# A change to a kernel

A Trainium2 kernel in raw Bass. Each change is traced through the code before it is run; then its result is given, and at the end why.

## The inputs

From the reference program:

~~~python
kernel_name = 'mk_dlrm_tower_d1_rec_r8_2e50d0'
~~~

The reference program's inputs, by name, type and shape:

~~~text
dense_ctx: float32 [2048, 16]
ids: int32 [2048, 27]
tbl_0: float32 [1250, 128]
tbl_1: float32 [12500, 128]
tbl_2: float32 [1000, 128]
tbl_3: float32 [1000, 128]
tbl_4: float32 [1250, 128]
tbl_5: float32 [1250, 128]
tbl_6: float32 [1000, 128]
tbl_7: float32 [1000, 128]
tbl_8: float32 [1000, 128]
tbl_9: float32 [125000, 128]
tbl_10: float32 [12500, 128]
tbl_11: float32 [12500, 128]
tbl_12: float32 [1000, 128]
tbl_13: float32 [12500, 128]
tbl_14: float32 [1250, 128]
tbl_15: float32 [12500, 128]
tbl_16: float32 [1000, 128]
tbl_17: float32 [1250, 128]
tbl_18: float32 [1250, 128]
tbl_19: float32 [1000, 128]
tbl_20: float32 [12500, 128]
tbl_21: float32 [1250, 128]
tbl_22: float32 [1000, 128]
tbl_23: float32 [12500, 128]
tbl_24: float32 [1000, 128]
tbl_25: float32 [12500, 128]
tbl_26: float32 [1000, 128]
W_top1: float32 [367, 512]
b_top1: float32 [512]
W_top2: float32 [512, 256]
b_top2: float32 [256]
W_top3: float32 [256, 1]
~~~

## The kernel

This version passes the check below.

~~~python
import concourse.bass as bass
from concourse import mybir
from contextlib import ExitStack
P = 128
BATCH, D = 2048, 128
FEATURES = 27
DENSE = 16
ONEHOT = [2, 3, 6, 7, 8, 12, 16, 19, 22, 24, 26]
GATHERED = [f for f in range(FEATURES) if f not in ONEHOT]
NG, NO = len(GATHERED), len(ONEHOT)
DMA_RING = 4096
BLK = 256
BLOCKS = BATCH // BLK
TILES = BLK // P
NT = BATCH // P
QUAD = 4
NQ = BLK // QUAD
PAD = P // QUAD
VOCAB = 1000
CHUNKS = 8
VP = VOCAB // CHUNKS
PART = 2
PARTS = CHUNKS // PART
MASK_RING = 5
FIRST_RING = MASK_RING + 4
FIRST_PARTS = NO * PARTS
IDB_RING = 3
GROUP = 4
NGR = NG // GROUP
SLOTS = GATHERED + ONEHOT
SLOT = FEATURES
RING = 5
PAIRS = (NO + 1) // 2
def lookup(b, f):
    return NO * b + f
def pair(b, v):
    return PAIRS * b + v
def mask_slot(n):
    return n % FIRST_RING if n < FIRST_PARTS else (n - FIRST_PARTS) % MASK_RING
def mask_before(n):
    return max((m + 1 for m in range(n) if mask_slot(m) == mask_slot(n)), default=0)
def group(t, g):
    return NGR * t + g
UNIT_Q = 8
UNITS = NQ // UNIT_Q
UNITS_TILE = UNITS // TILES
H1, H2 = 512, 256
M1, M2 = H1 // P, H2 // P
MLP_STEPS = M1 + M2 + 1
MLP_FREED = M2 + 1
STRIDE = FEATURES + 1
KMAX = 13
I_CHUNKS = [(0, 9), (9, 18), (18, 26)]
DENSE_HALF = DENSE // 2
DENSE_AT = 9 * KMAX
FAR_AT = 8 * KMAX
BIAS_AT = FAR_AT + 13
K_ROWS = [DENSE_AT + DENSE_HALF, DENSE_AT + DENSE_HALF, BIAS_AT + 1]
PARTS_UNTIL = [6, 12, 18, 24, 29, 34, 39, NO * PARTS]
SPLIT_Z_AT, LAYER1_AT, SPLIT_H1_AT, LAYER2_AT, LAYER3_AT = 3, (3, 4, 5, 6), (5, 7), 7, 0
LATE_LAYER2_AT, LATE_LAYER3_AT = 1, 2
LATE_LAYER1_AT = 5
LOAD_Z_AT = 1
GROUPS_AT = {0: 0, 1: 1, 2: 2, 3: 3}
FIRST_GROUPS_AT = {1: 0, 2: 1, 4: 2, 6: 3}
def unit_parts(u):
    return [(k // PARTS, k % PARTS) for k in range(PARTS_UNTIL[u - 1] if u > 0 else 0, PARTS_UNTIL[u])]
def build(nc, ids_gather, ids_onehot, dense, tables, w1, b1, w2, b2, w3, y):
    f32, f32r, i32 = mybir.dt.float32, mybir.dt.float32r, mybir.dt.int32
    ALU = mybir.AluOpType
    ACT = mybir.ActivationFunctionType
    dots_dram = nc.dram_tensor("dots_dram", (BLOCKS, P, FEATURES * NQ), f32).ap()
    with ExitStack() as ctx:
        def sb(name, shape, dt):
            return ctx.enter_context(nc.sbuf_tensor(name, shape, dt))
        def pb(name, shape):
            return ctx.enter_context(nc.psum_tensor(name, shape, f32))
        def sem(name):
            return ctx.enter_context(nc.semaphore(name))
        tab_hi = sb("tab_hi", [P, NO, CHUNKS, D], f32r)
        tab_lo = sb("tab_lo", [P, NO, CHUNKS, D], f32r)
        emb = sb("emb", [P, 2, BLK * SLOT], f32)
        rows = sb("rows", [P, RING, GROUP, D], f32)
        idx = sb("idx", [P, NG * NT], i32)
        idb = sb("idb", [P, IDB_RING, BLK], i32)
        mask = sb("mask", [P, MASK_RING, PART, BLK], f32r)
        dots = sb("dots", [P, 2, FEATURES * NQ], f32)
        zT = sb("zT", [P, 3, BLK], f32)
        z_hi = sb("z_hi", [P, 3, BLK], f32r)
        z_lo = sb("z_lo", [P, 3, BLK], f32r)
        w1_hi = sb("w1_hi", [P, 3, H1], f32r)
        w1_lo = sb("w1_lo", [P, 3, H1], f32r)
        w2_hi = sb("w2_hi", [P, M1, H2], f32r)
        w2_lo = sb("w2_lo", [P, M1, H2], f32r)
        w3_sb = sb("w3_sb", [P, M2], f32)
        b2_sb = sb("b2_sb", [P, M2], f32)
        h1_hi = sb("h1_hi", [P, M1, BLK], f32r)
        h1_lo = sb("h1_lo", [P, M1, BLK], f32r)
        h2 = sb("h2", [P, M2, BLK], f32)
        ident = sb("ident", [P, P], f32)
        cmp_i = sb("cmp_i", [P, CHUNKS], i32)
        cmp = sb("cmp", [P, CHUNKS], f32)
        STAGES = 6
        staged = [emb[0:VP, 1, k * CHUNKS * D:(k + 1) * CHUNKS * D] for k in range(STAGES)]
        first_idb = [dots[:, f // STAGES, f % STAGES * BLK:(f % STAGES + 1) * BLK].bitcast(i32) for f in range(NO)]
        masks_at = ([mask[:, k] for k in range(MASK_RING)]
                    + [x[:, 2 * k:2 * k + 2, :] for x in (h1_hi, h1_lo) for k in range(M1 // 2)])
        w1_staged = dots[:, 1, 0:3 * H1].rearrange("p (c n) -> p c n", c=3)
        w2_staged = [zT[:, c, :] for c in range(3)] + [h2[:, 0, :]]
        samples = [emb[:, k, :].rearrange("p (b s) -> p b s", s=SLOT) for k in range(2)]
        Y_ROWS, Y_COLS = PAD * (QUAD - 1) + 1, BLK // QUAD
        tile_ps = pb("tile_ps", [P, 2, 512])
        onehot_ps = pb("onehot_ps", [P, 2, 512])
        dots_ps = pb("dots_ps", [P, 2, 512])
        mlp_ps = pb("mlp_ps", [P, 2, 512])
        idx_in = sem("idx_in")
        table_in = [sem(f"table_in{f}") for f in range(NO)]
        first_idb_in = [sem(f"first_idb_in{f}") for f in range(NO)]
        idb_in = [sem(f"idb_in{k}") for k in range(IDB_RING)]
        w1_in = sem("w1_in")
        weights_in = sem("weights_in")
        gathered = [sem(f"gathered{k}") for k in range(RING)]
        ident_zeroed = sem("ident_zeroed")
        ident_ready = sem("ident_ready")
        cmp_iota = sem("cmp_iota")
        cmp_ready = sem("cmp_ready")
        hi_ready = sem("hi_ready")
        lo_ready = sem("lo_ready")
        dots_ps_zero = sem("dots_ps_zero")
        mask_ready = sem("mask_ready")
        mask_used = sem("mask_used")
        tile_ps_full = sem("tile_ps_full")
        tile_ps_empty = sem("tile_ps_empty")
        onehot_ps_empty = sem("onehot_ps_empty")
        dots_ps_full = sem("dots_ps_full")
        dots_ps_empty = sem("dots_ps_empty")
        mlp_ps_full = sem("mlp_ps_full")
        mlp_ps_empty = sem("mlp_ps_empty")
        dots_out = [sem(f"dots_out{k}") for k in range(2)]
        last_out = [sem(f"last_out{q}") for q in range(TILES)]
        z_in = [sem(f"z_in{c}") for c in range(3)]
        late_z_in = [sem(f"late_z_in{c}") for c in range(3)]
        late_dense_in = sem("late_dense_in")
        last_z_in = [sem(f"last_z_in{c}") for c in range(3)]
        dense_in = sem("dense_in")
        z_hi_ready = sem("z_hi_ready")
        z_split = sem("z_split")
        w1_hi_ready = sem("w1_hi_ready")
        w1_lo_ready = sem("w1_lo_ready")
        w2_hi_ready = sem("w2_hi_ready")
        w2_lo_ready = sem("w2_lo_ready")
        ones_ready = sem("ones_ready")
        h1_hi_ready = sem("h1_hi_ready")
        h1_split = sem("h1_split")
        relu2_half_done = sem("relu2_half_done")
        y_out = sem("y_out")
        block = ctx.enter_context(nc.Block())
        LAST = BLOCKS - 1
        LAST_HALF = FEATURES * NQ // TILES
        def dots_store(b, at, src, ng, s):
            dst = bass.AP(dots_dram.tensor, b * P * FEATURES * NQ + at + s * ng,
                          [[FEATURES * QUAD * ng, FEATURES], [QUAD * ng, FEATURES], [1, ng]])
            return dst, src[PAD * s:PAD * s + FEATURES, :].rearrange("p (j g) -> p j g", g=ng)
        def z_loads(b, at, cols, ng):
            row, first = QUAD * ng, b * P * FEATURES * NQ + at
            for c, (a, z) in enumerate(I_CHUNKS):
                yield c, zT[0:(z - a) * KMAX, c, cols], bass.AP(
                    dots_dram.tensor, first + (STRIDE * a + 1) * row,
                    [[row, KMAX], [STRIDE * row, z - a], [1, row]])
            yield 2, zT[FAR_AT:FAR_AT + 13, 2, cols], bass.AP(
                dots_dram.tensor, first + (KMAX + 1) * row, [[STRIDE * row, 13], [1, row]])
        def z_loads_tile(q):
            return z_loads(LAST, q * P * LAST_HALF, slice(q * P, (q + 1) * P), NQ // TILES)
        def dense_load(b):
            return (zT[DENSE_AT:DENSE_AT + DENSE_HALF, 0:2, :],
                    dense[:, b * BLK:(b + 1) * BLK].rearrange("(c p) x -> p c x", c=2))
        last_quarters = [ps[:, i, 0:BLK] for ps in (tile_ps, onehot_ps) for i in range(2)]
        def y_ps(b):
            return dots_ps if b == LAST - 1 else mlp_ps
        def hidden2(b):
            return h2 if b < LAST else zT
        def y_at(b):
            return h2[0:Y_ROWS, 0, 0:Y_COLS] if b < LAST else zT[0:Y_ROWS, 2, 0:Y_COLS]
        @block.sync
        def _(sp):
            def load_idb(b, f):
                n = lookup(b - 1, f)
                if n >= IDB_RING:
                    sp.wait_ge(mask_ready, FIRST_PARTS + PARTS * (n - IDB_RING + 1))
                sp.dma_start(idb[:, n % IDB_RING, :],
                             ids_onehot[f:f + 1, b * BLK:(b + 1) * BLK].broadcast_to([P, BLK])
                             ).then_inc(idb_in[n % IDB_RING], 16)
            def load_first_idb(f):
                sp.dma_start(first_idb[f], ids_onehot[f:f + 1, 0:BLK].broadcast_to([P, BLK])
                             ).then_inc(first_idb_in[f], 16)
            def load_table(f):
                if f >= STAGES:
                    sp.wait_ge(lo_ready, f - STAGES + 1)
                for a, z in ((0, 112), (112, VP)):
                    sp.dma_start(staged[f % STAGES][a:z, :],
                                 tables[ONEHOT[f]].rearrange("(p c) d -> p (c d)", c=CHUNKS)[a:z, :]
                                 ).then_inc(table_in[f], 16)
            def load_weights():
                sp.wait_ge(mask_ready, FIRST_PARTS)
                row = 0
                for c, rows_in in enumerate(K_ROWS[:2] + [BIAS_AT]):
                    sp.dma_start(w1_staged[0:rows_in, c, :], w1[row:row + rows_in, :]).then_inc(w1_in, 16)
                    row += rows_in
                sp.dma_start(w1_staged[BIAS_AT:BIAS_AT + 1, 2, :], b1).then_inc(w1_in, 16)
                for c in range(M1):
                    sp.dma_start(w2_staged[c], w2[c * P:(c + 1) * P, :]).then_inc(weights_in, 16)
                sp.dma_start(w3_sb[:, :], w3).then_inc(weights_in, 16)
                sp.dma_start(b2_sb[:, :], b2).then_inc(weights_in, 16)
            def load_dense(b):
                if b == 0:
                    sp.wait_ge(ones_ready, 1)
                else:
                    sp.wait_ge(z_split, 3 * b)
                sp.dma_start(*dense_load(b)).then_inc(dense_in, 16)
            def store_dots(b, at, src, ng, landed, samples_of_quad=range(QUAD)):
                for s in samples_of_quad:
                    sp.dma_start(*dots_store(b, at, src, ng, s)).then_inc(landed, 16)
            def store_y(b):
                sp.wait_ge(mlp_ps_empty, MLP_FREED * (b + 1) if b < LAST else MLP_FREED * (b + 1) - 1)
                sp.dma_start(y[0:1, b * BLK:(b + 1) * BLK].rearrange("o (q n) -> (o q) n", q=QUAD),
                             h2[0:Y_ROWS:PAD, 0, 0:Y_COLS] if b < LAST else zT[0:Y_ROWS:PAD, 2, 0:Y_COLS]
                             ).then_inc(y_out, 16)
            sp.dma_start(idx[:, :], ids_gather).then_inc(idx_in, 16)
            for f in range(NO):
                load_first_idb(f)
                load_table(f)
            for f in range(IDB_RING):
                load_idb(1, f)
            load_weights()
            for b in range(BLOCKS):
                if b > 0:
                    sp.wait_ge(dots_ps_empty, UNITS * b)
                    store_dots(b - 1, 0, dots[:, (b - 1) % 2, :], NQ, dots_out[(b - 1) % 2], range(QUAD // 2))
                if b < LAST:
                    load_idb(b + 1, IDB_RING)
                if b > 0:
                    store_dots(b - 1, 0, dots[:, (b - 1) % 2, :], NQ, dots_out[(b - 1) % 2],
                               range(QUAD // 2, QUAD))
                    load_dense(b - 1)
                if b < LAST:
                    load_idb(b + 1, IDB_RING + 1)
                if 2 <= b < LAST:
                    store_y(b - 2)
                if b < LAST:
                    for f in range(IDB_RING + 2, NO):
                        load_idb(b + 1, f)
                if b + 2 < BLOCKS:
                    for f in range(IDB_RING):
                        load_idb(b + 2, f)
            sp.wait_ge(dots_out[(LAST - 1) % 2], 16 * QUAD * ((LAST - 1) // 2 + 1))
            for c, dst, src in z_loads(LAST - 1, 0, slice(0, BLK), NQ):
                sp.dma_start(dst, src).then_inc(z_in[c], 16)
            for q in range(TILES):
                sp.wait_ge(dots_ps_empty, UNITS * LAST + UNITS_TILE * (q + 1))
                store_dots(LAST, q * P * LAST_HALF, dots[:, LAST % 2, q * LAST_HALF:(q + 1) * LAST_HALF],
                           NQ // TILES, last_out[q], range(QUAD) if q == 0 else range(QUAD // 2))
                if q == 0:
                    store_y(LAST - 2)
            sp.wait_ge(z_split, 3 * LAST)
            sp.wait_ge(last_out[TILES - 1], 16 * QUAD)
            for c, dst, src in z_loads_tile(TILES - 1):
                if c < 2:
                    sp.dma_start(dst, src).then_inc(last_z_in[c], 16)
            store_y(LAST - 1)
            sp.wait_ge(y_out, 16 * LAST)
            store_y(LAST)
            sp.wait_ge(y_out, 16 * BLOCKS)
        @block.gpsimd
        def _(pool):
            nc.gpsimd.iota(cmp_i[:, :], pattern=[[1, CHUNKS]], base=0, channel_multiplier=CHUNKS
                           ).then_inc(cmp_iota, 1)
            nc.gpsimd.memset(ident[:, :], 0.0).then_inc(ident_zeroed, 1)
            pool.wait_ge(ident_zeroed, 1)
            nc.gpsimd.affine_select(out=ident[:, :], in_=ident[:, :], compare_op=ALU.not_equal, fill=1.0,
                                    base=0, pattern=[[-1, P]], channel_multiplier=1).then_inc(ident_ready, 1)
            pool.wait_ge(ident_ready, 1)
            pool.wait_ge(idx_in, 16)
            for t in range(NT):
                for g in range(NGR):
                    n = group(t, g)
                    if n >= RING:
                        pool.wait_ge(tile_ps_full, n - RING + 1)
                    for i in range(GROUP):
                        feature, at = SLOTS[GROUP * g + i], GROUP * n + i
                        nc.gpsimd.indirect_dma_start(
                            rows[:, n % RING, i, :], None, tables[feature][:, :],
                            bass.IndirectOffsetOnAxis(idx[:, at:at + 1], 0)
                            ).then_inc(gathered[n % RING], 16)
            pool.wait_ge(z_split, 3 * LAST)
            nc.gpsimd.dma_start(*dense_load(LAST)).then_inc(late_dense_in, 16)
            pool.wait_ge(last_out[0], 16 * QUAD)
            for c, dst, src in z_loads_tile(0):
                nc.gpsimd.dma_start(dst, src).then_inc(late_z_in[c], 16)
            pool.wait_ge(last_out[TILES - 1], 16 * QUAD)
            for c, dst, src in z_loads_tile(TILES - 1):
                if c == 2:
                    nc.gpsimd.dma_start(dst, src).then_inc(last_z_in[c], 16)
        @block.scalar
        def _(act):
            def split_hi(f):
                act.wait_ge(table_in[f], 32)
                nc.scalar.copy(tab_hi[0:VP, f, :, :].rearrange("p c d -> p (c d)"), staged[f % STAGES]
                               ).then_inc(hi_ready, 1)
            def empty_onehot(b, v):
                a, z = 2 * v, min(2 * v + 2, NO)
                act.wait_ge(mask_used, PARTS * lookup(b, z))
                nc.scalar.copy(samples[b % 2][:, :, NG + a:NG + z],
                               onehot_ps[:, pair(b, v) % 2, 0:(z - a) * BLK].rearrange(
                                   "p (k b) -> p b k", k=z - a)
                               ).then_inc(onehot_ps_empty, 1)
            def empty_group(t, g):
                b, q, at = t // TILES, t % TILES, GROUP * g
                n = group(t, g)
                act.wait_ge(tile_ps_full, n + 1)
                nc.scalar.copy(samples[b % 2][:, q * P:(q + 1) * P, at:at + GROUP],
                               tile_ps[:, n % 2, :].rearrange("p (k b) -> p b k", k=GROUP)
                               ).then_inc(tile_ps_empty, 1)
            def empty_dots(b, u):
                act.wait_ge(dots_ps_full, UNITS * b + u + 1)
                if u == 0 and b == 1:
                    act.wait_ge(w1_lo_ready, 1)
                if u == 0 and b >= 2:
                    act.wait_ge(dots_out[b % 2], 16 * QUAD * (b // 2))
                if b < LAST:
                    dst = dots[:, b % 2, :].rearrange("p (j g) -> p j g", g=NQ)
                    at = u * UNIT_Q
                else:
                    q = u // UNITS_TILE
                    dst = dots[:, b % 2, :].rearrange("p (q j g) -> p q j g", q=TILES, j=FEATURES)[:, q]
                    at = u % UNITS_TILE * UNIT_Q
                nc.scalar.copy(dst[:, :, at:at + UNIT_Q],
                               dots_ps[:, u % 2, 0:UNIT_Q * FEATURES].rearrange("p (c j) -> p j c", c=UNIT_Q)
                               ).then_inc(dots_ps_empty, 1)
            def load_z(b):
                if b == 0:
                    act.wait_ge(ones_ready, 1)
                else:
                    act.wait_ge(z_split, 3 * b)
                act.wait_ge(dots_out[b % 2], 16 * QUAD * (b // 2 + 1))
                for c, dst, src in z_loads(b, 0, slice(0, BLK), NQ):
                    act.dma_start(dst, src).then_inc(z_in[c], 16)
            def relu1(b, k):
                act.wait_ge(mlp_ps_full, MLP_STEPS * b + 2 * k + 2)
                nc.scalar.activation(h1_hi[:, 2 * k:2 * k + 2, :].rearrange("p m b -> p (m b)"),
                                     mlp_ps[:, k, :], ACT.Relu).then_inc(h1_hi_ready, 1)
            def relu1_quarter(m):
                act.wait_ge(mlp_ps_full, MLP_STEPS * LAST + m)
                nc.scalar.activation(h1_hi[:, m, :], last_quarters[m], ACT.Relu).then_inc(h1_hi_ready, 1)
            def relu2(b):
                if 0 < b < LAST:
                    act.wait_ge(y_out, 16 * b)
                for m in range(M2 if b < LAST else M2 - 1):
                    act.wait_ge(mlp_ps_full, MLP_STEPS * b + M1 + m + 1)
                    nc.scalar.activation(hidden2(b)[:, m, :], mlp_ps[:, m, 0:BLK], ACT.Relu, bias=b2_sb[:, m:m + 1]
                                         ).then_inc(mlp_ps_empty, 1)
            def empty_y(b):
                act.wait_ge(mlp_ps_full, MLP_STEPS * (b + 1) + (M1 if b == LAST - 1 else 0))
                nc.scalar.copy(y_at(b), y_ps(b)[0:Y_ROWS, 0, 0:Y_COLS]).then_inc(mlp_ps_empty, 1)
            def split_w1_hi():
                act.wait_ge(w1_in, 16 * 4)
                for c in range(3):
                    moved = nc.scalar.copy(w1_hi[0:K_ROWS[c], c, :], w1_staged[0:K_ROWS[c], c, :])
                moved.then_inc(w1_hi_ready, 1)
            def split_w2_hi():
                act.wait_ge(weights_in, 16 * (M1 + 2))
                for c in range(M1):
                    moved = nc.scalar.copy(w2_hi[:, c, :], w2_staged[c])
                moved.then_inc(w2_hi_ready, 1)
            split_hi(0)
            split_hi(1)
            for f in range(NO):
                if f + 2 < NO:
                    split_hi(f + 2)
                if f % 2 == 1 or f == NO - 1:
                    empty_onehot(0, f // 2)
                if f in FIRST_GROUPS_AT:
                    empty_group(0, FIRST_GROUPS_AT[f])
            for b in range(BLOCKS):
                for u in range(UNITS):
                    t = TILES * b + u // UNITS_TILE + 1
                    g = GROUPS_AT[u % UNITS_TILE]
                    if t < NT:
                        if t == TILES and g == 0:
                            act.wait_ge(lo_ready, NO)
                        empty_group(t, g)
                    empty_dots(b, u)
                    if b < LAST:
                        for f, h in unit_parts(u):
                            if h == PARTS - 1 and (f % 2 == 1 or f == NO - 1):
                                if b == 0 and f == 1:
                                    act.wait_ge(lo_ready, NO)
                                empty_onehot(b + 1, f // 2)
                    if b == 0 and u == 4:
                        split_w1_hi()
                    if b == 0 and u == 5:
                        split_w2_hi()
                    if 0 < b < LAST and u == LOAD_Z_AT:
                        load_z(b - 1)
                    if 1 < b < LAST and u == LAYER3_AT:
                        empty_y(b - 2)
                    if b == LAST and u == LATE_LAYER2_AT:
                        relu2(b - 2)
                    if b == LAST and u == LATE_LAYER3_AT:
                        empty_y(b - 2)
                    if 0 < b < LAST:
                        for k in range(M1 // 2):
                            if u == LAYER1_AT[2 * k + 1]:
                                relu1(b - 1, k)
                        if u == LAYER2_AT and b < LAST - 1:
                            relu2(b - 1)
            act.wait_ge(dots_ps_empty, UNITS * BLOCKS)
            for s in range(QUAD // 2, QUAD):
                act.dma_start(*dots_store(LAST, (TILES - 1) * P * LAST_HALF, dots[:, LAST % 2, (TILES - 1) * LAST_HALF:],
                                          NQ // TILES, s)).then_inc(last_out[TILES - 1], 16)
            for k in range(M1 // 2):
                relu1(LAST - 1, k)
            relu2(LAST - 1)
            for m in range(M1):
                relu1_quarter(m)
            empty_y(LAST - 1)
            relu2(LAST)
            empty_y(LAST)
        @block.vector
        def _(dve):
            def masks(b, f, h):
                k = lookup(b - 1, f)
                if h == 0 and b == 0:
                    dve.wait_ge(first_idb_in[f], 16)
                if h == 0 and b > 0:
                    dve.wait_ge(idb_in[k % IDB_RING], 16 * (k // IDB_RING + 1))
                ids = first_idb[f] if b == 0 else idb[:, k % IDB_RING, :]
                n = PARTS * lookup(b, f) + h
                if mask_before(n) > 0:
                    dve.wait_ge(mask_used, mask_before(n))
                for c in range(PART):
                    at = h * PART + c
                    made = nc.vector.tensor_scalar(masks_at[mask_slot(n)][0:VP, c, :], ids[0:VP, :],
                                                   cmp[0:VP, at:at + 1], None, ALU.is_equal)
                made.then_inc(mask_ready, 1)
            def split_lo(f):
                dve.wait_ge(hi_ready, f + 1)
                nc.vector.tensor_tensor(
                    tab_lo[0:VP, f, :, :].rearrange("p c d -> p (c d)"), staged[f % STAGES],
                    tab_hi[0:VP, f, :, :].rearrange("p c d -> p (c d)").bitcast(f32),
                    ALU.subtract).then_inc(lo_ready, 1)
            def split_w1_lo():
                dve.wait_ge(w1_hi_ready, 1)
                for c in range(3):
                    made = nc.vector.tensor_tensor(w1_lo[0:K_ROWS[c], c, :], w1_staged[0:K_ROWS[c], c, :],
                                                   w1_hi[0:K_ROWS[c], c, :].bitcast(f32), ALU.subtract)
                made.then_inc(w1_lo_ready, 1)
            def split_w2_lo():
                dve.wait_ge(w2_hi_ready, 1)
                for c in range(M1):
                    made = nc.vector.tensor_tensor(w2_lo[:, c, :], w2_staged[c],
                                                   w2_hi[:, c, :].bitcast(f32), ALU.subtract)
                made.then_inc(w2_lo_ready, 1)
                dve.wait_ge(w2_lo_ready, 1)
                nc.vector.memset(zT[BIAS_AT // 32 * 32:P, 2, :], 1.0).then_inc(ones_ready, 1)
            def split_z(b, c):
                if c == 0:
                    dve.wait_ge(dense_in, 16 * (b + 1))
                dve.wait_ge(z_in[c], (32 if c == 2 else 16) * (b + 1))
                nc.vector.tensor_copy(z_hi[0:K_ROWS[c], c, :], zT[0:K_ROWS[c], c, :]
                                      ).then_inc(z_hi_ready, 1)
                dve.wait_ge(z_hi_ready, 3 * b + c + 1)
                nc.vector.tensor_tensor(z_lo[0:K_ROWS[c], c, :], zT[0:K_ROWS[c], c, :],
                                        z_hi[0:K_ROWS[c], c, :].bitcast(f32), ALU.subtract
                                        ).then_inc(z_split, 1)
            def split_z_tile(q, c):
                if q == 0:
                    if c == 0:
                        dve.wait_ge(late_dense_in, 16)
                    dve.wait_ge(late_z_in[c], 32 if c == 2 else 16)
                else:
                    dve.wait_ge(last_z_in[c], 32 if c == 2 else 16)
                k, cols = K_ROWS[c], slice(q * P, (q + 1) * P)
                nc.vector.tensor_copy(z_hi[0:k, c, cols], zT[0:k, c, cols]).then_inc(z_hi_ready, 1)
                dve.wait_ge(z_hi_ready, 3 * (LAST + q) + c + 1)
                nc.vector.tensor_tensor(z_lo[0:k, c, cols], zT[0:k, c, cols], z_hi[0:k, c, cols].bitcast(f32),
                                        ALU.subtract).then_inc(z_split, 1)
            def split_h1(b, k):
                dve.wait_ge(h1_hi_ready, M1 // 2 * b + k + 1)
                lo, hi = [x[:, 2 * k:2 * k + 2, :].rearrange("p m b -> p (m b)") for x in (h1_lo, h1_hi)]
                nc.vector.scalar_tensor_tensor(lo, mlp_ps[:, k, :], 0.0, hi.bitcast(f32), ALU.max,
                                               ALU.subtract).then_inc(h1_split, 1)
            def split_h1_quarter(m):
                dve.wait_ge(h1_hi_ready, M1 // 2 * LAST + m + 1)
                nc.vector.scalar_tensor_tensor(h1_lo[:, m, :], last_quarters[m], 0.0, h1_hi[:, m, :].bitcast(f32),
                                               ALU.max, ALU.subtract).then_inc(h1_split, 1)
            def relu2_half():
                dve.wait_ge(mlp_ps_full, MLP_STEPS * LAST + M1 + M2)
                nc.vector.tensor_scalar(hidden2(LAST)[:, 1, :], mlp_ps[:, 1, 0:BLK], b2_sb[:, 1:2], 0.0, ALU.add,
                                        ALU.max).then_inc(relu2_half_done, 1)
            dve.wait_ge(cmp_iota, 1)
            nc.vector.tensor_copy(cmp[:, :], cmp_i[:, :]).then_inc(cmp_ready, 1)
            nc.vector.memset(dots_ps[:, :, :], 0.0).then_inc(dots_ps_zero, 1)
            dve.wait_ge(cmp_ready, 1)
            for f in range(NO):
                for h in range(PARTS):
                    masks(0, f, h)
                    if f > 0 and h == PARTS // 2 - 1:
                        split_lo(f - 1)
            split_lo(NO - 1)
            for b in range(BLOCKS):
                for u in range(UNITS):
                    if b < LAST:
                        for i, (f, h) in enumerate(unit_parts(u)):
                            masks(b + 1, f, h)
                            if b > 0 and u == SPLIT_Z_AT and i % 2 == 1:
                                split_z(b - 1, i // 2)
                            if b > 0 and i == 1 and u in SPLIT_H1_AT:
                                split_h1(b - 1, SPLIT_H1_AT.index(u))
                    if b == 0 and u == 4:
                        split_w1_lo()
                    if b == 0 and u == 5:
                        split_w2_lo()
            for c in range(3):
                split_z(LAST - 1, c)
            for k in range(M1 // 2):
                split_h1(LAST - 1, k)
            for q in range(TILES):
                for c in range(3):
                    split_z_tile(q, c)
            for m in range(M1):
                split_h1_quarter(m)
            relu2_half()
        @block.tensor
        def _(pe):
            def onehot(b, f, h):
                n = pair(b, f // 2)
                if f % 2 == 0 and h == 0 and n >= 2:
                    pe.wait_ge(onehot_ps_empty, n - 1)
                if b == 0 and h == 0:
                    pe.wait_ge(lo_ready, f + 1)
                out = onehot_ps[:, n % 2, f % 2 * BLK:(f % 2 + 1) * BLK]
                k = PARTS * lookup(b, f) + h
                pe.wait_ge(mask_ready, k + 1)
                for c in range(PART):
                    at = h * PART + c
                    ones = masks_at[mask_slot(k)][0:VP, c, :]
                    nc.tensor.matmul(out, tab_hi[0:VP, f, at, :], ones, start=(at == 0), stop=False)
                    done = nc.tensor.matmul(out, tab_lo[0:VP, f, at, :], ones,
                                            start=False, stop=(at == CHUNKS - 1))
                done.then_inc(mask_used, 1)
            def tile_group(t, g):
                n = group(t, g)
                if n >= 2:
                    pe.wait_ge(tile_ps_empty, n - 1)
                pe.wait_ge(gathered[n % RING], 16 * GROUP * (n // RING + 1))
                for i in range(GROUP):
                    done = nc.tensor.transpose(tile_ps[:, n % 2, i * P:(i + 1) * P], rows[:, n % RING, i, :],
                                               ident[:, :])
                done.then_inc(tile_ps_full, 1)
            def dot_unit(b, u):
                n = UNITS * b + u
                if n >= 2:
                    pe.wait_ge(dots_ps_empty, n - 1)
                if u % UNITS_TILE == 0:
                    pe.wait_ge(tile_ps_empty, group(TILES * b + u // UNITS_TILE + 1, 0))
                    pe.wait_ge(onehot_ps_empty, pair(b + 1, 0))
                for i in range(UNIT_Q):
                    for s in range(QUAD):
                        sample = samples[b % 2][:, (u * UNIT_Q + i) * QUAD + s, 0:FEATURES]
                        done = nc.tensor.matmul(
                            dots_ps[PAD * s:PAD * s + FEATURES, u % 2, i * FEATURES:(i + 1) * FEATURES],
                            sample, sample, start=True, stop=True)
                done.then_inc(dots_ps_full, 1)
            def product(out, w_hi, w_lo, x_hi, x_lo, first, last):
                nc.tensor.matmul(out, w_hi, x_hi, start=first, stop=False)
                nc.tensor.matmul(out, w_lo, x_hi, start=False, stop=False)
                return nc.tensor.matmul(out, w_hi, x_lo, start=False, stop=last)
            def layer1(b, m):
                if m == 0 and b > 0:
                    pe.wait_ge(mlp_ps_empty, MLP_FREED * b)
                if m == 0 and b == 0:
                    pe.wait_ge(w1_lo_ready, 1)
                for c in range(3):
                    if m == 0:
                        pe.wait_ge(z_split, 3 * b + c + 1)
                    k, cols = K_ROWS[c], slice(m * P, (m + 1) * P)
                    done = product(mlp_ps[:, m // 2, m % 2 * BLK:(m % 2 + 1) * BLK],
                                   w1_hi[0:k, c, cols], w1_lo[0:k, c, cols],
                                   z_hi[0:k, c, :], z_lo[0:k, c, :], c == 0, c == 2)
                done.then_inc(mlp_ps_full, 1)
            def layer2(b):
                if b == 0:
                    pe.wait_ge(w2_lo_ready, 1)
                for m in range(M2):
                    for c in range(M1):
                        if m == 0 and c % 2 == 0:
                            pe.wait_ge(h1_split, M1 // 2 * b + c // 2 + 1)
                        cols = slice(m * P, (m + 1) * P)
                        done = product(mlp_ps[:, m, 0:BLK], w2_hi[:, c, cols], w2_lo[:, c, cols],
                                       h1_hi[:, c, :], h1_lo[:, c, :], c == 0, c == M1 - 1)
                    done.then_inc(mlp_ps_full, 1)
            def layer3(b):
                if b == 0:
                    pe.wait_ge(weights_in, 16 * (M1 + 2))
                pe.wait_ge(mlp_ps_empty, MLP_FREED * b + (M2 if b < LAST else M2 - 1))
                if b == LAST:
                    pe.wait_ge(relu2_half_done, 1)
                if b == LAST - 1:
                    pe.wait_ge(dots_ps_empty, UNITS * BLOCKS)
                for c in range(M2):
                    for q in range(QUAD):
                        if b < LAST:
                            at = q * NQ // QUAD
                            x = hidden2(b)[:, c, 0:BLK].rearrange("p (s g) -> p g s", s=QUAD)[:, at:at + NQ // QUAD, :]
                        else:
                            at = q % 2 * NQ // QUAD
                            x = hidden2(b)[:, c, q // 2 * P:(q // 2 + 1) * P].rearrange(
                                "p (s g) -> p g s", s=QUAD)[:, at:at + NQ // QUAD, :]
                        done = nc.tensor.matmul(y_ps(b)[PAD * q:PAD * q + 1, 0, 0:Y_COLS], w3_sb[:, c:c + 1], x,
                                                start=(c == 0), stop=(c == M2 - 1))
                done.then_inc(mlp_ps_full, 1)
            def last_layer1():
                pe.wait_ge(tile_ps_empty, group(NT, 0))
                for c in range(3):
                    pe.wait_ge(z_split, 3 * (LAST + TILES - 1) + c + 1)
                    for m in range(M1):
                        k, cols = K_ROWS[c], slice(m * P, (m + 1) * P)
                        done = product(last_quarters[m], w1_hi[0:k, c, cols], w1_lo[0:k, c, cols],
                                       z_hi[0:k, c, :], z_lo[0:k, c, :], c == 0, c == 2)
                        if c == 2:
                            done.then_inc(mlp_ps_full, 1)
            def last_layer2():
                pe.wait_ge(mlp_ps_empty, MLP_FREED * (LAST - 1) + M2)
                for c in range(M1):
                    pe.wait_ge(h1_split, M1 // 2 * LAST + c + 1)
                    for m in range(M2):
                        cols = slice(m * P, (m + 1) * P)
                        done = product(mlp_ps[:, m, 0:BLK], w2_hi[:, c, cols], w2_lo[:, c, cols],
                                       h1_hi[:, c, :], h1_lo[:, c, :], c == 0, c == M1 - 1)
                        if c == M1 - 1:
                            done.then_inc(mlp_ps_full, 1)
            pe.wait_ge(ident_ready, 1)
            for f in range(NO):
                for h in range(PARTS):
                    onehot(0, f, h)
                if f in FIRST_GROUPS_AT:
                    tile_group(0, FIRST_GROUPS_AT[f])
            pe.wait_ge(dots_ps_zero, 1)
            for b in range(BLOCKS):
                for u in range(UNITS):
                    t = TILES * b + u // UNITS_TILE + 1
                    if t < NT:
                        tile_group(t, GROUPS_AT[u % UNITS_TILE])
                    dot_unit(b, u)
                    if b < LAST:
                        for f, h in unit_parts(u):
                            onehot(b + 1, f, h)
                    if 1 < b < LAST and u == LAYER3_AT:
                        layer3(b - 2)
                    if b == LAST and u == LATE_LAYER2_AT:
                        layer2(b - 2)
                    if b == LAST and u == LATE_LAYER3_AT:
                        layer3(b - 2)
                    if b == LAST and u == LATE_LAYER1_AT:
                        for m in range(M1 // 2):
                            layer1(b - 1, m)
                    if 0 < b < LAST:
                        if u in LAYER1_AT:
                            layer1(b - 1, LAYER1_AT.index(u))
                        if u == LAYER2_AT and b < LAST - 1:
                            layer2(b - 1)
            for m in range(M1 // 2, M1):
                layer1(LAST - 1, m)
            layer2(LAST - 1)
            last_layer1()
            layer3(LAST - 1)
            last_layer2()
            layer3(LAST)
def pair_column(a, c):
    i, j = min(a, c), max(a, c)
    return j * (j - 1) // 2 + i
def layer1_rows():
    pairs = FEATURES * (FEATURES - 1) // 2
    def pair(row):
        return pair_column(SLOTS[row // FEATURES], SLOTS[row % FEATURES])
    order = []
    for c, (a, z) in enumerate(I_CHUNKS):
        order += [pair(STRIDE * i + k) for k in range(1, KMAX + 1) for i in range(a, z)]
        if c < 2:
            order += [pairs + c * DENSE_HALF + i for i in range(DENSE_HALF)]
    order += [pair(STRIDE * i + KMAX + 1) for i in range(13)]
    return order
def kernel(**inputs):
    import numpy as _np
    import concourse.bacc as _bacc
    from concourse import mybir as _mybir
    from concourse.bass_utils import run_bass_kernel_spmd as _run
    nc = _bacc.Bacc("TRN2", target_bir_lowering=False, num_devices=1,
                    dynamic_dma_scratch_size=DMA_RING)
    ids = _np.asarray(inputs["ids"])
    dense = _np.asarray(inputs["dense_ctx"])
    split = (BLOCKS - 1) * BLK
    arrays = {
        "ids_gather": _np.stack([ids[t * P:(t + 1) * P, f] for t in range(NT) for f in GATHERED], axis=1),
        "ids_onehot": ids[:, ONEHOT].T,
        "dense": _np.concatenate([
            dense[:split].reshape(BLOCKS - 1, NQ, QUAD, DENSE).transpose(3, 0, 2, 1).reshape(DENSE, -1),
            dense[split:].reshape(TILES, NQ // TILES, QUAD, DENSE).transpose(3, 0, 2, 1).reshape(DENSE, -1),
        ], axis=1),
        "w1": _np.asarray(inputs["W_top1"])[layer1_rows(), :],
        "b1": _np.asarray(inputs["b_top1"]).reshape(1, H1),
        "w2": _np.asarray(inputs["W_top2"]),
        "b2": _np.asarray(inputs["b_top2"]).reshape(M2, P).T,
        "w3": _np.asarray(inputs["W_top3"]).reshape(M2, P).T,
    }
    for f in range(FEATURES):
        arrays[f"tbl_{f}"] = _np.asarray(inputs[f"tbl_{f}"])
    arrays = {k: _np.ascontiguousarray(v) for k, v in arrays.items()}
    aps = {k: nc.dram_tensor(k, v.shape, _mybir.dt.from_np(v.dtype), kind="ExternalInput").ap()
           for k, v in arrays.items()}
    y = nc.dram_tensor("y", (1, BATCH), _mybir.dt.float32, kind="ExternalOutput").ap()
    build(nc, aps["ids_gather"], aps["ids_onehot"], aps["dense"], [aps[f"tbl_{f}"] for f in range(FEATURES)],
          aps["w1"], aps["b1"], aps["w2"], aps["b2"], aps["w3"], y)
    r = _run(nc, [arrays], core_ids=[0])
    return r.results[0]["y"].reshape(BATCH, 1)
~~~

## The check

Each version is built for the chip and then run in the instruction-level simulator with its race detector on. The run must end, and the outputs must be finite and agree with the reference within bounds. A version can fail by a data race, a semaphore race, a deadlock, NaN or inf, wrong values, a read of memory that it has not written, or a refusal by the build. The simulator fills memory that was never written with NaN and refuses most reads of bytes that still belong to an earlier tile.

## Change 1, to the kernel above

~~~diff
--- before.py
+++ after.py
@@ -24,6 +24,9 @@
 MASK_RING = 5
 FIRST_RING = MASK_RING + 4
 FIRST_PARTS = NO * PARTS
+ACT_FEATURES = [2, 3, 5, 6, 8, 9, 10]
+ACT_PART = PARTS - 1
+IDS_RING = 4
 IDB_RING = 3
 GROUP = 4
 NGR = NG // GROUP
@@ -39,6 +42,12 @@
     return n % FIRST_RING if n < FIRST_PARTS else (n - FIRST_PARTS) % MASK_RING
 def mask_before(n):
     return max((m + 1 for m in range(n) if mask_slot(m) == mask_slot(n)), default=0)
+def by_act(b, f, h):
+    return b == 0 and h == ACT_PART and f in ACT_FEATURES
+def act_masks(f):
+    return sum(g <= f for g in ACT_FEATURES)
+def dve_masks(n):
+    return n - sum(PARTS * f + ACT_PART < n for f in ACT_FEATURES)
 def group(t, g):
     return NGR * t + g
 UNIT_Q = 8
@@ -102,7 +111,8 @@
         cmp = sb("cmp", [P, CHUNKS], f32)
         STAGES = 6
         staged = [emb[0:VP, 1, k * CHUNKS * D:(k + 1) * CHUNKS * D] for k in range(STAGES)]
-        first_idb = [dots[:, f // STAGES, f % STAGES * BLK:(f % STAGES + 1) * BLK].bitcast(i32) for f in range(NO)]
+        first_ids = h2[0:NO, 1, :].bitcast(i32)
+        first_idf = dots[:, 0, 0:BLK]
         masks_at = ([mask[:, k] for k in range(MASK_RING)]
                     + [x[:, 2 * k:2 * k + 2, :] for x in (h1_hi, h1_lo) for k in range(M1 // 2)])
         w1_staged = dots[:, 1, 0:3 * H1].rearrange("p (c n) -> p c n", c=3)
@@ -115,7 +125,12 @@
         mlp_ps = pb("mlp_ps", [P, 2, 512])
         idx_in = sem("idx_in")
         table_in = [sem(f"table_in{f}") for f in range(NO)]
-        first_idb_in = [sem(f"first_idb_in{f}") for f in range(NO)]
+        first_ids_in = sem("first_ids_in")
+        first_idf_zeroed = sem("first_idf_zeroed")
+        first_idf_ready = sem("first_idf_ready")
+        first_idb_ready = sem("first_idb_ready")
+        act_distance = sem("act_distance")
+        act_mask_ready = sem("act_mask_ready")
         idb_in = [sem(f"idb_in{k}") for k in range(IDB_RING)]
         w1_in = sem("w1_in")
         weights_in = sem("weights_in")
@@ -174,6 +189,7 @@
         def dense_load(b):
             return (zT[DENSE_AT:DENSE_AT + DENSE_HALF, 0:2, :],
                     dense[:, b * BLK:(b + 1) * BLK].rearrange("(c p) x -> p c x", c=2))
+        first_idb = [mlp_ps[:, k // 2, k % 2 * BLK:(k % 2 + 1) * BLK] for k in range(IDS_RING)]
         last_quarters = [ps[:, i, 0:BLK] for ps in (tile_ps, onehot_ps) for i in range(2)]
         def y_ps(b):
             return dots_ps if b == LAST - 1 else mlp_ps
@@ -186,13 +202,10 @@
             def load_idb(b, f):
                 n = lookup(b - 1, f)
                 if n >= IDB_RING:
-                    sp.wait_ge(mask_ready, FIRST_PARTS + PARTS * (n - IDB_RING + 1))
+                    sp.wait_ge(mask_ready, dve_masks(FIRST_PARTS + PARTS * (n - IDB_RING + 1)))
                 sp.dma_start(idb[:, n % IDB_RING, :],
                              ids_onehot[f:f + 1, b * BLK:(b + 1) * BLK].broadcast_to([P, BLK])
                              ).then_inc(idb_in[n % IDB_RING], 16)
-            def load_first_idb(f):
-                sp.dma_start(first_idb[f], ids_onehot[f:f + 1, 0:BLK].broadcast_to([P, BLK])
-                             ).then_inc(first_idb_in[f], 16)
             def load_table(f):
                 if f >= STAGES:
                     sp.wait_ge(lo_ready, f - STAGES + 1)
@@ -201,7 +214,6 @@
                                  tables[ONEHOT[f]].rearrange("(p c) d -> p (c d)", c=CHUNKS)[a:z, :]
                                  ).then_inc(table_in[f], 16)
             def load_weights():
-                sp.wait_ge(mask_ready, FIRST_PARTS)
                 row = 0
                 for c, rows_in in enumerate(K_ROWS[:2] + [BIAS_AT]):
                     sp.dma_start(w1_staged[0:rows_in, c, :], w1[row:row + rows_in, :]).then_inc(w1_in, 16)
@@ -225,9 +237,9 @@
                 sp.dma_start(y[0:1, b * BLK:(b + 1) * BLK].rearrange("o (q n) -> (o q) n", q=QUAD),
                              h2[0:Y_ROWS:PAD, 0, 0:Y_COLS] if b < LAST else zT[0:Y_ROWS:PAD, 2, 0:Y_COLS]
                              ).then_inc(y_out, 16)
+            sp.dma_start(first_ids, ids_onehot[:, 0:BLK]).then_inc(first_ids_in, 16)
             sp.dma_start(idx[:, :], ids_gather).then_inc(idx_in, 16)
             for f in range(NO):
-                load_first_idb(f)
                 load_table(f)
             for f in range(IDB_RING):
                 load_idb(1, f)
@@ -306,6 +318,21 @@
                 act.wait_ge(table_in[f], 32)
                 nc.scalar.copy(tab_hi[0:VP, f, :, :].rearrange("p c d -> p (c d)"), staged[f % STAGES]
                                ).then_inc(hi_ready, 1)
+            def act_mask(f):
+                n = PARTS * f + ACT_PART
+                slot = masks_at[mask_slot(n)][0:VP]
+                act.wait_ge(cmp_ready, 1)
+                act.wait_ge(first_idb_ready, f + 1)
+                if mask_before(n) > 0:
+                    act.wait_ge(mask_used, mask_before(n))
+                for c in range(PART):
+                    at = ACT_PART * PART + c
+                    far = nc.scalar.activation(slot[:, c, :], first_idb[f % IDS_RING][0:VP, :], ACT.Abs,
+                                               bias=cmp[0:VP, at:at + 1], scale=-1.0)
+                far.then_inc(act_distance, 1)
+                act.wait_ge(act_distance, act_masks(f))
+                nc.scalar.activation(slot, slot.bitcast(f32), ACT.Relu, bias=1.0, scale=-1.0
+                                     ).then_inc(act_mask_ready, 1)
             def empty_onehot(b, v):
                 a, z = 2 * v, min(2 * v + 2, NO)
                 act.wait_ge(mask_used, PARTS * lookup(b, z))
@@ -371,15 +398,15 @@
                 for c in range(M1):
                     moved = nc.scalar.copy(w2_hi[:, c, :], w2_staged[c])
                 moved.then_inc(w2_hi_ready, 1)
-            split_hi(0)
-            split_hi(1)
             for f in range(NO):
-                if f + 2 < NO:
-                    split_hi(f + 2)
-                if f % 2 == 1 or f == NO - 1:
-                    empty_onehot(0, f // 2)
-                if f in FIRST_GROUPS_AT:
-                    empty_group(0, FIRST_GROUPS_AT[f])
+                split_hi(f)
+                if f in ACT_FEATURES:
+                    act_mask(f)
+                if f > 0 and f % 2 == 0:
+                    empty_onehot(0, f // 2 - 1)
+                if f - 1 in FIRST_GROUPS_AT:
+                    empty_group(0, FIRST_GROUPS_AT[f - 1])
+            empty_onehot(0, PAIRS - 1)
             for b in range(BLOCKS):
                 for u in range(UNITS):
                     t = TILES * b + u // UNITS_TILE + 1
@@ -430,10 +457,10 @@
             def masks(b, f, h):
                 k = lookup(b - 1, f)
                 if h == 0 and b == 0:
-                    dve.wait_ge(first_idb_in[f], 16)
+                    dve.wait_ge(first_idb_ready, f + 1)
                 if h == 0 and b > 0:
                     dve.wait_ge(idb_in[k % IDB_RING], 16 * (k // IDB_RING + 1))
-                ids = first_idb[f] if b == 0 else idb[:, k % IDB_RING, :]
+                ids = first_idb[f % IDS_RING] if b == 0 else idb[:, k % IDB_RING, :]
                 n = PARTS * lookup(b, f) + h
                 if mask_before(n) > 0:
                     dve.wait_ge(mask_used, mask_before(n))
@@ -497,13 +524,18 @@
                 dve.wait_ge(mlp_ps_full, MLP_STEPS * LAST + M1 + M2)
                 nc.vector.tensor_scalar(hidden2(LAST)[:, 1, :], mlp_ps[:, 1, 0:BLK], b2_sb[:, 1:2], 0.0, ALU.add,
                                         ALU.max).then_inc(relu2_half_done, 1)
+            nc.vector.memset(first_idf, 0.0).then_inc(first_idf_zeroed, 1)
             dve.wait_ge(cmp_iota, 1)
             nc.vector.tensor_copy(cmp[:, :], cmp_i[:, :]).then_inc(cmp_ready, 1)
+            dve.wait_ge(first_idf_zeroed, 1)
+            dve.wait_ge(first_ids_in, 16)
+            nc.vector.tensor_copy(first_idf[0:NO, :], first_ids).then_inc(first_idf_ready, 1)
             nc.vector.memset(dots_ps[:, :, :], 0.0).then_inc(dots_ps_zero, 1)
             dve.wait_ge(cmp_ready, 1)
             for f in range(NO):
                 for h in range(PARTS):
-                    masks(0, f, h)
+                    if not by_act(0, f, h):
+                        masks(0, f, h)
                     if f > 0 and h == PARTS // 2 - 1:
                         split_lo(f - 1)
             split_lo(NO - 1)
@@ -540,7 +572,10 @@
                     pe.wait_ge(lo_ready, f + 1)
                 out = onehot_ps[:, n % 2, f % 2 * BLK:(f % 2 + 1) * BLK]
                 k = PARTS * lookup(b, f) + h
-                pe.wait_ge(mask_ready, k + 1)
+                if by_act(b, f, h):
+                    pe.wait_ge(act_mask_ready, act_masks(f))
+                else:
+                    pe.wait_ge(mask_ready, dve_masks(k + 1))
                 for c in range(PART):
                     at = h * PART + c
                     ones = masks_at[mask_slot(k)][0:VP, c, :]
@@ -639,10 +674,18 @@
                                        h1_hi[:, c, :], h1_lo[:, c, :], c == 0, c == M1 - 1)
                         if c == M1 - 1:
                             done.then_inc(mlp_ps_full, 1)
+            def broadcast_ids(f):
+                nc.tensor.matmul(first_idb[f % IDS_RING], ident[:, f:f + 1].broadcast_to([P, P]), first_idf,
+                                 start=True, stop=True).then_inc(first_idb_ready, 1)
             pe.wait_ge(ident_ready, 1)
+            pe.wait_ge(first_idf_ready, 1)
+            for f in range(IDS_RING):
+                broadcast_ids(f)
             for f in range(NO):
                 for h in range(PARTS):
                     onehot(0, f, h)
+                if f + IDS_RING < NO:
+                    broadcast_ids(f + IDS_RING)
                 if f in FIRST_GROUPS_AT:
                     tile_group(0, FIRST_GROUPS_AT[f])
             pe.wait_ge(dots_ps_zero, 1)
~~~

### Trace

1. Hunks in the diff's order.
- Constants: `ACT_FEATURES`, `ACT_PART = 3`, `IDS_RING = 4`, and helpers `by_act`, `act_masks`, `dve_masks`.
- `first_idb` leaves `dots`. `first_ids` is `h2[0:11, 1, :]` as i32 and `first_idf` is `dots[:, 0, 0:256]`.
- Semaphores: `first_idb_in` goes; six others arrive.
- New `first_idb`: four 1 KiB slots in `mlp_ps`, slots 0 and 1 in bank 0, slots 2 and 3 in bank 1.
- sync: `load_idb` waits a converted count; `load_first_idb` goes; `load_weights` loses `wait_ge(mask_ready, FIRST_PARTS)`; one load of `first_ids` is added.
- scalar: `act_mask`, and a reordered first loop.
- vector: `masks(0, ...)` reads PSUM ids; a memset and a copy prepare `first_idf`; seven masks are skipped.
- tensor: `onehot` picks its wait; `broadcast_ids` is added.

2. Does the removed wait in `load_weights` expose anything? It protected old ids in `dots[:, 1]`. The destinations now are `dots[:, 1, 0:1536]`, `zT[:, 0:3]`, `h2[:, 0, :]`, `w3_sb` and `b2_sb`. The new ids use `dots[:, 0]` and `h2[:, 1]`, which are disjoint, and masks use `mask`, `h1_hi` and `h1_lo`. This closes.

3. Who writes `first_idf`? `memset(first_idf, 0.0)` covers 128 partitions, then the copy of 11 rows waits for `first_idf_zeroed` and `first_ids_in` at 16. PE waits `first_idf_ready`. The first later writer is `empty_dots(0, 0)`, which waits `dots_ps_full`, incremented by a later matmul; the Trainium skill's TensorE page says matmuls complete in program order. The bytes are safe.

4. Values. `broadcast_ids(f)` has stationary entry [k, m] = ident[k, f], so every output row is `first_idf[f, :]`. Rows 11 to 127 are zero, so no NaN enters. On ACT, |cmp - id| followed by Relu(1 - distance) gives 1 at distance 0 and 0 otherwise. Integers under 1024 are small enough that rounding cannot turn a nonzero distance below 1. Output partitions are 0:125, and `cmp` is ready through `cmp_ready`. The values are right.

5. Counts. `dve_masks(44)` is 37: 44 minus the seven features. For f = 0, h = 3, `dve_masks(4)` is 4. For f = 2, h = 2, k + 1 = 11, and 4*2+3 = 11 is not below 11, so the result is 11. For f = 3, h = 0, k + 1 = 13 gives 12, because DVE skipped number 11. `act_masks(2)` is 1 and `act_masks(10)` is 7. Each distance wait matches one increment per feature. Counts agree.

6. Deadlock? ACT at f = 2 performs split_hi(2), then act_mask(2) with n = 11, `mask_before` = 3, so three parts of feature 0 suffice. Then `empty_onehot(0, 0)` waits mask_used 8. PE needs lo_ready 2 for feature 1; DVE gives it after masks (2,0) and (2,1), needing hi_ready 2, already past. A middle trip, f = 6: act_mask needs mask_used 19, features 0 to 3 and three parts of feature 4; lo_ready 5 comes in DVE's f = 5 trip. At f = 10 the need is 35, three parts of feature 8, likewise available. PE's tile_group(0, 2) after f = 4 needs group 0 emptied, done in ACT's f = 2 trip. No cycle appears.

7. Is a PSUM ids slot overwritten early? `broadcast_ids(4)` writes slot 0 after onehot(0,0,3) has waited for mask_ready 4, so DVE has finished feature 0. For feature 2, slot 2 is rewritten by `broadcast_ids(6)` after PE waited 11 DVE masks and act_mask_ready 1. By bytes, the slots are protected.

8. Are they protected by bank? At the start PE issues `for f in range(IDS_RING): broadcast_ids(f)` with no wait between. The first matmul writes `mlp_ps[:, 0, 0:256]` and raises `first_idb_ready` to 1. DVE's masks(0, 0, 0) waits `first_idb_ready, 1` and reads that bank 0 slot. Meanwhile `broadcast_ids(1)` writes `mlp_ps[:, 0, 256:512]`, also bank 0, all quadrants. What orders the two? DVE waits only for 1, and PE waits for nothing from DVE between broadcasts 0 and 1. Nothing orders them.

9. The Trainium skill's PSUM page says a TensorE write and a VectorE read of one bank × quadrant at once is a collision even at disjoint columns, so guarding must be by bank. The wait for 1 is insufficient by that rule. DVE may be delayed at that instant by its `dots_ps` memset, but that is duration, not a dependency.

10. Does it recur? After onehot(0,0,3), `broadcast_ids(4)` writes slot 0 in bank 0. DVE may be at masks(0, 1, 2) or (0, 1, 3), reading slot 1 in bank 0. PE's latest waits are lo_ready 1 and mask_ready 4, while those masks are numbers 7 and 8. Unordered again. At f = 2, broadcast 6 goes to bank 1 while feature 3's reads of slot 3 are awaited only by the later onehot(0, 3, h).

11. ACT against DVE: act_mask(2) reads slot 2 once `first_idb_ready` is 3 and mask_used is 3; DVE masks (2, 0..2) and (3, h) read bank 1 with no semaphore between the engines. The same PSUM page counts reads against reads too. For comparison, `last_quarters` places each half-bank quarter in its own bank, and `relu2` with `relu2_half` split by bank. The sharing is new with this change.

12. Other new operands: ACT and DVE may read fp32 PSUM, the two-slot mask views are legal, and the broadcast stationary has its partitions in dim 0. Whether the builder takes the bias 1.0 as it stands, the printed lines do not decide. Later `layer1` writes to `mlp_ps` follow PE's waits for all first masks. No earlier fault shows.

13. Weighing: byte ordering, counts, values and deadlock all close. The open item is the shared banks of `mlp_ps`, met first between broadcast 1 and DVE's first mask, then at broadcast 4 and between ACT and DVE. The forecast is a bank conflict; the remaining doubt is whether the check demands order at bank level for disjoint columns.

Verdict before the run: it fails with a data race (chance of passing: 30 in 100).

### Result

The version failed with a data race.

~~~text
PsumBankConflict: PSUM bank conflict (core 0): DVE READ(mlp_ps) and the earlier PE WRITE(mlp_ps) both use PSUM bank 6, partitions 0-31, and nothing orders them: the earlier instruction is PE instruction #2 and engine DVE is only synchronized with PE instructions through #1.
Prior Instruction I-3059 :  PE Matmult out=[dt.float32@mlp_ps_set+256:[[1024, 128], [1, 256]]] in=[dt.float32@dots_set:[[3456, 128], [1, 256]], dt.float32@ident_set+1:[[128, 128], [0, 128]]] start_tensor_calc=True stop_tensor_calc=True tile_size=(128, 128) tile_position=(0, 0)  update:S[first_idb_ready]++1
Current Instruction I-1754 : DVE TensorScalarPtr wait:S[first_idb_ready]>=1 out=[dt.float32r@mask_set:[[2560, 125], [1, 256]]] in=[dt.float32@mlp_ps_set:[[1024, 125], [1, 256]], dt.float32@cmp_set:[[8, 125], [1, 1]]] op0=AluOpType.is_equal reverse0=False op1=AluOpType.bypass reverse1=False apply_transpose=False is_tensor_scalar_addr=False is_scalar_tensor_tensor=False is_tensor_tensor_scan=False negate_second_output=False 
~~~

## Trying a fix

Step 8 found it: PE instruction #2, the second broadcast at `mlp_ps_set+256`, shares PSUM bank 6 with the DVE read gated by `first_idb_ready>=1`. Steps 10 and 11 name its recurrences. Repair: write, publish and recycle slots by bank pair, with ACT reading after DVE.

~~~diff
--- before.py
+++ after.py
@@ -49,4 +49,6 @@
 def dve_masks(n):
     return n - sum(PARTS * f + ACT_PART < n for f in ACT_FEATURES)
+def ids_written(f):
+    return min(f // 2 * 2 + 2, NO)
 def group(t, g):
     return NGR * t + g
@@ -323,5 +325,6 @@
                 slot = masks_at[mask_slot(n)][0:VP]
                 act.wait_ge(cmp_ready, 1)
-                act.wait_ge(first_idb_ready, f + 1)
+                act.wait_ge(first_idb_ready, ids_written(f))
+                act.wait_ge(mask_ready, dve_masks(PARTS * ids_written(f)))
                 if mask_before(n) > 0:
                     act.wait_ge(mask_used, mask_before(n))
@@ -458,5 +461,5 @@
                 k = lookup(b - 1, f)
                 if h == 0 and b == 0:
-                    dve.wait_ge(first_idb_ready, f + 1)
+                    dve.wait_ge(first_idb_ready, ids_written(f))
                 if h == 0 and b > 0:
                     dve.wait_ge(idb_in[k % IDB_RING], 16 * (k // IDB_RING + 1))
@@ -685,6 +688,7 @@
                 for h in range(PARTS):
                     onehot(0, f, h)
-                if f + IDS_RING < NO:
-                    broadcast_ids(f + IDS_RING)
+                if f % 2 == 1:
+                    for g in range(f + IDS_RING - 1, min(f + IDS_RING + 1, NO)):
+                        broadcast_ids(g)
                 if f in FIRST_GROUPS_AT:
                     tile_group(0, FIRST_GROUPS_AT[f])
~~~

Each bank is now filled before DVE reads it, read by ACT only after DVE's masks of both features, and rewritten after PE has waited for all of them. The new risk is a deadlock at ACT's `mask_ready` wait. For f = 6 it needs mask 31, which needs 23 used masks and `hi_ready` 7; both precede mask 27. No cycle appears, so a pass is likely, barring a hidden fault elsewhere. Chance of passing: 86 in 100.

The patched version passed the check.

The run confirms that the pair named in the message is ordered and that the added waits do not deadlock in the simulator; the patched version was not run on a chip. The patch cures the fault. It gives up the overlap of `act_mask` with DVE's masks of the same bank pair, and slots are refilled two at a time. The ACT wait and the regrouped broadcasts were not tested alone, so no run shows that either is necessary; the case for them rests on the bank rule.

## Why change 1 failed

The deciding rule goes by PSUM bank and 32-partition quadrant, not by column, and comes from the Trainium skill's PSUM page. Before the change DVE read the first ids in `dots`, in SBUF, and nothing used `mlp_ps` in this phase.

A chip would be exposed as well: the page reports a collision error and mostly wrong data for a reader that overlaps a TensorE write. Whether these two instructions would overlap in time on hardware is not run.

The trace in hindsight. Step 8 decided it, and step 9 supplied the bank rule; both hold. The recounts hold: `dve_masks(44)` is 37, `dve_masks(13)` is 12, and `mask_before` gives 3, 19 and 35 for masks 11, 27 and 43. One sentence of step 10 says too much: feature 3's reads are not awaited only by the later `onehot(0, 3, h)`. Before broadcast 6, PE has waited `lo_ready` 3 in `onehot(0, 2, 0)`, and DVE issues `split_lo(2)` after masks (3, 0) and (3, 1), so only the reads of masks (3, 2) on DVE and (3, 3) on ACT remain unordered with it. The result settles the doubt in step 13: the checker does demand order by bank for disjoint columns. The further places in steps 10 and 11 (broadcast 4 against feature 1's masks, ACT against DVE reads) follow from the code and the same rule, but no run reported them alone; the patched version orders both. Step 12 left the constant `bias=1.0` to unprinted builder code; the patched version keeps that line and passes.

To carry over. When a change packs several small PSUM buffers into one bank, check that any two accesses by different engines to the same bank and 32-partition quadrant are ordered one way or the other, reads against reads included, even where their columns are disjoint.
